# A change to a kernel

A Trainium2 kernel in raw Bass. Each change is traced through the code before it is run; then its result is given, and at the end why.

## The inputs

The reference program's inputs, by name, type and shape:

~~~text
x: float32 [64, 128, 256]
adj: float32 [128, 128]
L0_gnn_Wq: float32 [256, 256]
L0_gnn_Wk: float32 [256, 256]
L0_gnn_Wv: float32 [256, 256]
L1_gnn_w_qkv: float32 [256, 768]
L1_gnn_w_proj: float32 [256, 256]
L1_gnn_b_proj: float32 [256]
L1_gnn_ln_gamma: float32 [256]
L1_gnn_ln_beta: float32 [256]
~~~

## The kernel

This version passes the check below.

~~~python
import concourse.bass as bass
from concourse import mybir
from contextlib import ExitStack
def gnn_two_layer_kernel(nc, x, adj, wq0, wk0, wv0, w_qkv, w_proj, b_proj, gamma, beta, out):
    fp32 = mybir.dt.float32
    f32r = mybir.dt.float32r
    ALU = mybir.AluOpType
    ACT = mybir.ActivationFunctionType
    BATCH, N, D = x.shape
    H = 8
    HD = D // H
    S = 2
    C = D // 128
    R = 128 // HD
    J = S * C
    PAIRS = BATCH // S
    HALF = C * S * N // 2
    EPS = 1e-5
    SCALE = float(HD) ** -0.5
    MASKED = 1e30
    LOOP_FROM, LOOP_TO = 6, PAIRS - 2
    x_pairs = x.rearrange("(p s) n d -> p n s d", s=S)
    out_pairs = out.rearrange("(p s) n d -> p n s d", s=S)
    ctx = ExitStack()
    with ctx:
        def sb(name, shape, dt=fp32):
            return ctx.enter_context(nc.sbuf_tensor(name, shape, dt))
        def sem(name):
            return ctx.enter_context(nc.semaphore(name))
        wq0_sb = sb("wq0_sb", [128, C, D])
        wk0_sb = sb("wk0_sb", [128, C, D])
        wv0_sb = sb("wv0_sb", [128, C, D])
        wqkv_sb = sb("wqkv_sb", [128, C, 3 * D])
        wproj_sb = sb("wproj_sb", [128, C, D])
        adj_sb = sb("adj_sb", [N, N])
        bias_bc = sb("bias_bc", [128, D])
        bias2 = sb("bias2", [128, S, D])
        gamma_bc = sb("gamma_bc", [128, D])
        beta_bc = sb("beta_bc", [128, D])
        beta2 = sb("beta2", [128, S, D])
        ident = sb("ident", [128, 128])
        mask_sb = sb("mask_sb", [N, N])
        eps_c = sb("eps_c", [128, S])
        mhalf_c = sb("mhalf_c", [128, S])
        m_hi = sb("m_hi", [128, C, D], f32r)
        m_lo = sb("m_lo", [128, C, D], f32r)
        wu_hi = sb("wu_hi", [128, C, S, D + N], f32r)
        wu_lo = sb("wu_lo", [128, C, S, D + N], f32r)
        wqk_hi = sb("wqk_hi", [128, C, 2 * D], f32r)
        wqk_lo = sb("wqk_lo", [128, C, 2 * D], f32r)
        wv1_hi = sb("wv1_hi", [128, C, D], f32r)
        wv1_lo = sb("wv1_lo", [128, C, D], f32r)
        wp_hi = sb("wp_hi", [128, C, D], f32r)
        wp_lo = sb("wp_lo", [128, C, D], f32r)
        x_sb = [sb(f"x_sb{b}", [N, S, D]) for b in range(2)]
        xT_hi = sb("xT_hi", [128, C, S, N], f32r)
        xT_lo = sb("xT_lo", [128, C, S, N], f32r)
        v0_sb = sb("v0_sb", [N, S, D])
        relm = sb("relm", [N, S, N])
        sq_junk = sb("sq_junk", [N, S, N])
        ssq = sb("ssq", [N, S])
        rnorm = sb("rnorm", [N, S])
        y0 = sb("y0", [N, S, D])
        st0 = sb("st0", [N, S, 6])
        mv0 = sb("mv0", [N, S, 2])
        ve0 = sb("ve0", [N, S])
        rstd0 = sb("rstd0", [N, S])
        x1 = [sb(f"x1_{b}", [N, S, D]) for b in range(2)]
        x1b = [sb(f"x1b_{b}", [N, S, D]) for b in range(2)]
        x1T_hi = sb("x1T_hi", [128, C, S, N], f32r)
        x1T_lo = sb("x1T_lo", [128, C, S, N], f32r)
        qT = sb("qT", [128, C, S, N])
        kT = sb("kT", [128, C, S, N])
        v1 = [sb(f"v1_{b}", [N, S, D]) for b in range(2)]
        nmax = sb("nmax", [N, R, J])
        rsum = sb("rsum", [N, R, J])
        rinv = sb("rinv", [N, R, J])
        prob = [sb(f"prob{b}", [N, R, J, N]) for b in range(2)]
        pT = sb("pT", [N, R, J, N])
        oT_hi = sb("oT_hi", [128, S, C, N], f32r)
        oT_lo = sb("oT_lo", [128, S, C, N], f32r)
        o_sb = sb("o_sb", [N, S, D])
        ores = sb("ores", [N, S, D])
        og = sb("og", [N, S, D])
        y1 = sb("y1", [N, S, D])
        st1 = sb("st1", [N, S, 6])
        mv1 = sb("mv1", [N, S, 2])
        ve1 = sb("ve1", [N, S])
        rstd1 = sb("rstd1", [N, S])
        st2 = sb("st2", [N, S, 6])
        mv2 = sb("mv2", [N, S, 2])
        ve2 = sb("ve2", [N, S])
        rstd2 = sb("rstd2", [N, S])
        x2 = [sb(f"x2_{b}", [N, S, D]) for b in range(2)]
        score = [ctx.enter_context(nc.psum_tensor(f"score{r}", [128, J, N], fp32)) for r in range(R)]
        work = [ctx.enter_context(nc.psum_tensor(f"work{b}", [128, 512], fp32)) for b in range(4)]
        vr_bank, rt_bank, o0_bank = [work[2], work[3]], work[1], work[2]
        xT_bank, pT_bank = work[3], [work[0], work[0], work[1], work[2]]
        u_bank, ot_bank, x1T_bank, pr_bank = work[0], work[1], work[2], work[3]
        q_bank, k_bank, v1_bank = work[0], work[1], work[3]
        weights_loaded = sem("weights_loaded")
        ident_zeroed = sem("ident_zeroed")
        ident_ready = sem("ident_ready")
        pool_consts = sem("pool_consts")
        m_made = sem("m_made")
        wvT_made = sem("wvT_made")
        setup_step = sem("setup_step")
        setup_done = sem("setup_done")
        x_loaded = [sem(f"x_loaded{b}") for b in range(2)]
        x2_stored = [sem(f"x2_stored{b}") for b in range(2)]
        xT_made = sem("xT_made")
        u_made = sem("u_made")
        vr_made = [sem(f"vr_made{s}") for s in range(S)]
        rel_made = sem("rel_made")
        o0_made = sem("o0_made")
        x1T_made = sem("x1T_made")
        q_made = sem("q_made")
        k_made = sem("k_made")
        v1_made = sem("v1_made")
        scores_made = sem("scores_made")
        pT_made = [sem(f"pT_made{r}") for r in range(R)]
        oT_made = sem("oT_made")
        pr_made = sem("pr_made")
        xT_hi_done = sem("xT_hi_done")
        u_hi_done = sem("u_hi_done")
        v0_done = [sem(f"v0_done{s}") for s in range(S)]
        ssq_done = sem("ssq_done")
        x1T_hi_done = sem("x1T_hi_done")
        q_done = sem("q_done")
        k_done = sem("k_done")
        v1_done = sem("v1_done")
        exp_done = [sem(f"exp_done{r}") for r in range(R)]
        pT_done = [sem(f"pT_done{r}") for r in range(R)]
        oT_hi_done = sem("oT_hi_done")
        xT_lo_done = sem("xT_lo_done")
        u_lo_done = sem("u_lo_done")
        relm_done = [sem(f"relm_done{s}") for s in range(S)]
        y0_done = sem("y0_done")
        st0_done = sem("st0_done")
        mv0_done = sem("mv0_done")
        x1_done = sem("x1_done")
        x1T_lo_done = sem("x1T_lo_done")
        max_done = [sem(f"max_done{r}") for r in range(R)]
        rinv_done = [sem(f"rinv_done{r}") for r in range(R)]
        oT_lo_done = sem("oT_lo_done")
        o_done = sem("o_done")
        st1_done = sem("st1_done")
        mv1_done = sem("mv1_done")
        og_done = sem("og_done")
        y1_done = sem("y1_done")
        st2_done = sem("st2_done")
        mv2_done = sem("mv2_done")
        x2_done = sem("x2_done")
        rnorm_done = sem("rnorm_done")
        ve0_done = sem("ve0_done")
        rstd0_done = sem("rstd0_done")
        x1b_done = sem("x1b_done")
        prob_done = [sem(f"prob_done{r}") for r in range(R)]
        ores_done = sem("ores_done")
        ve1_done = sem("ve1_done")
        rstd1_done = sem("rstd1_done")
        ve2_done = sem("ve2_done")
        rstd2_done = sem("rstd2_done")
        def wait(eng, semaphore, count):
            if not (isinstance(count, int) and count <= 0):
                eng.wait_ge(semaphore, count)
        def counts(eng, t):
            kept = {}
            def count(c):
                if isinstance(t, int):
                    return min(t + c, PAIRS)
                if c not in kept:
                    kept[c] = eng.snap(t + c)
                return kept[c]
            return count
        def dma_count(eng, t, c, b):
            if isinstance(t, int):
                return 8 * (t + c - b) + 16
            return eng.snap(8 * t + (8 * (c - b) + 16))
        def run_steps(eng, step):
            for t in range(LOOP_FROM):
                step(t, t % 2)
            with eng.Fori(LOOP_FROM, LOOP_TO - 1, 2) as t:
                step(t, 0)
                step(t + 1, 1)
            for t in range(LOOP_TO, PAIRS + 3):
                step(t, t % 2)
        def present(t, c):
            return not isinstance(t, int) or 0 <= t + c < PAIRS
        block = ctx.enter_context(nc.Block())
        @block.sync
        def _(sp):
            for dst, src in ((adj_sb, adj),
                             (wq0_sb, wq0.rearrange("(c p) n -> p c n", p=128)),
                             (wk0_sb, wk0.rearrange("(c p) n -> p c n", p=128)),
                             (wv0_sb, wv0.rearrange("(c p) n -> p c n", p=128)),
                             (wqkv_sb, w_qkv.rearrange("(c p) n -> p c n", p=128)),
                             (wproj_sb, w_proj.rearrange("(c p) n -> p c n", p=128)),
                             (bias_bc, b_proj.rearrange("(a n) -> a n", a=1).to_broadcast([128, D])),
                             (gamma_bc, gamma.rearrange("(a n) -> a n", a=1).to_broadcast([128, D])),
                             (beta_bc, beta.rearrange("(a n) -> a n", a=1).to_broadcast([128, D]))):
                sp.dma_start(dst[:], src).then_inc(weights_loaded, 16)
            for b in range(2):
                sp.dma_start(x_sb[b][:], x_pairs[b]).then_inc(x_loaded[b], 16)
            def step(t, b):
                count = counts(sp, t)
                if present(t, 2):
                    wait(sp, y0_done, count(1))
                    sp.dma_start(x_sb[b][:], x_pairs[t + 2]).then_inc(x_loaded[b], 16)
                if present(t, -3):
                    wait(sp, x2_done, count(-2))
                    sp.dma_start(out_pairs[t - 3], x2[1 - b][:]).then_inc(x2_stored[1 - b], 16)
            run_steps(sp, step)
            for b in range(2):
                sp.wait_ge(x2_stored[b], 16 * PAIRS // 2)
        @block.gpsimd
        def _(pool):
            nc.gpsimd.memset(ident[:], 0.0).then_inc(ident_zeroed, 1)
            nc.gpsimd.memset(eps_c[:], EPS).then_inc(pool_consts, 1)
            nc.gpsimd.memset(mhalf_c[:], -0.5).then_inc(pool_consts, 1)
            pool.wait_ge(ident_zeroed, 1)
            nc.gpsimd.affine_select(out=ident[:], in_=ident[:], compare_op=ALU.not_equal, fill=1.0, base=0,
                                    pattern=[[-1, 128]], channel_multiplier=1).then_inc(ident_ready, 1)
            pool.wait_ge(pool_consts, 2)
            pool.wait_ge(setup_done, 1)
            def inv_sqrt(mv, ve, ve_done, rstd, rstd_done, mv_ready, value):
                wait(pool, mv_ready, value)
                nc.gpsimd.tensor_tensor(ve[:], mv[:, :, 1], eps_c[:], ALU.add).then_inc(ve_done, 1)
                wait(pool, ve_done, value)
                nc.gpsimd.tensor_tensor(rstd[:], ve[:], mhalf_c[:], ALU.pow).then_inc(rstd_done, 1)
            def step(t, b):
                count = counts(pool, t)
                A, B, CC = present(t, 0), present(t, -1), present(t, -2)
                def normalise(r):
                    wait(pool, rinv_done[r], count(0))
                    nc.gpsimd.tensor_tensor(prob[1 - b][:, r], prob[1 - b][:, r],
                                            rinv[:, r].unsqueeze(2).to_broadcast([N, J, N]),
                                            ALU.mult).then_inc(prob_done[r], 1)
                if B:
                    wait(pool, x1_done, count(0))
                    wait(pool, ores_done, count(-2))
                    nc.gpsimd.tensor_tensor(x1b[1 - b][:], x1[1 - b][:], beta2[:], ALU.add).then_inc(x1b_done, 1)
                if A:
                    wait(pool, ssq_done, count(1))
                    nc.gpsimd.tensor_tensor(rnorm[:], ssq[:], mhalf_c[:], ALU.pow).then_inc(rnorm_done, 1)
                if B:
                    normalise(0)
                if A:
                    inv_sqrt(mv0, ve0, ve0_done, rstd0, rstd0_done, mv0_done, count(1))
                if B:
                    normalise(1)
                    normalise(2)
                if CC:
                    wait(pool, o_done, count(-1))
                    nc.gpsimd.tensor_tensor(ores[:], o_sb[:], x1b[b][:], ALU.add).then_inc(ores_done, 1)
                    inv_sqrt(mv1, ve1, ve1_done, rstd1, rstd1_done, mv1_done, count(-1))
                if B:
                    normalise(3)
                if CC:
                    inv_sqrt(mv2, ve2, ve2_done, rstd2, rstd2_done, mv2_done, count(-1))
            run_steps(pool, step)
        @block.scalar
        def _(act):
            act.wait_ge(setup_done, 1)
            def copy_xT(count):
                wait(act, xT_made, count(2))
                nc.scalar.copy(xT_hi[:].rearrange("p c s n -> p (c s n)"), xT_bank[:]).then_inc(xT_hi_done, 1)
            def copy_u(count):
                wait(act, u_made, count(2))
                nc.scalar.copy(wu_hi[:, :, :, D:D + N],
                               u_bank[:].rearrange("p (c s n) -> p c s n", c=C, s=S)).then_inc(u_hi_done, 1)
            def step(t, b):
                count = counts(act, t)
                A, B, CC, NEXT = present(t, 0), present(t, -1), present(t, -2), present(t, 1)
                def copy_v0(s):
                    wait(act, relm_done[s], count(1))
                    wait(act, o0_made, count(0))
                    nc.scalar.copy(v0_sb[:, s], vr_bank[s][:, 0:D]).then_inc(v0_done[s], 1)
                def copy_pT(r):
                    wait(act, pT_made[r], count(-1))
                    wait(act, oT_made, count(-2))
                    nc.scalar.copy(pT[:, r].rearrange("p j n -> p (j n)"), pT_bank[r][:]).then_inc(pT_done[r], 1)
                def exps(r):
                    wait(act, max_done[r], count(0))
                    wait(act, pT_made[r], count(-2))
                    for j in range(J):
                        last = nc.scalar.activation(prob[1 - b][:, r, j], score[r][:, j], ACT.Exp,
                                                    bias=nmax[:, r, j:j + 1], scale=-1.0,
                                                    accum_out=rsum[:, r, j:j + 1])
                    last.then_inc(exp_done[r], 1)
                if B:
                    wait(act, v1_made, count(0))
                    wait(act, oT_made, count(-2))
                    nc.scalar.copy(v1[1 - b][:].rearrange("p s n -> p (s n)"), v1_bank[:]).then_inc(v1_done, 1)
                if A:
                    copy_v0(0)
                    copy_v0(1)
                    wait(act, rel_made, count(1))
                    for s in range(S):
                        last = nc.scalar.activation(sq_junk[:, s], rt_bank[:, s * N:(s + 1) * N], ACT.Square,
                                                    accum_out=ssq[:, s:s + 1])
                    last.then_inc(ssq_done, 1)
                if CC:
                    copy_pT(0)
                if B:
                    exps(0)
                if NEXT:
                    copy_xT(count)
                if CC:
                    copy_pT(1)
                    copy_pT(2)
                    copy_pT(3)
                if B:
                    exps(1)
                if NEXT:
                    copy_u(count)
                if CC:
                    wait(act, oT_made, count(-1))
                    wait(act, pr_made, count(-2))
                    nc.scalar.copy(oT_hi[:].rearrange("p s c n -> p (s c n)"), ot_bank[:]).then_inc(oT_hi_done, 1)
                if A:
                    wait(act, x1T_made, count(1))
                    nc.scalar.copy(x1T_hi[:].rearrange("p c s n -> p (c s n)"), x1T_bank[:]).then_inc(x1T_hi_done, 1)
                if B:
                    exps(2)
                    exps(3)
                if A:
                    wait(act, q_made, count(1))
                    nc.scalar.copy(qT[:].rearrange("p c s n -> p (c s n)"), q_bank[:]).then_inc(q_done, 1)
                    wait(act, k_made, count(1))
                    nc.scalar.copy(kT[:].rearrange("p c s n -> p (c s n)"), k_bank[:]).then_inc(k_done, 1)
            copy_xT(lambda c: 1)
            copy_u(lambda c: 1)
            run_steps(act, step)
        @block.vector
        def _(dve):
            steps = [0]
            def in_turn(instruction):
                steps[0] += 1
                instruction.then_inc(setup_step, 1)
                dve.wait_ge(setup_step, steps[0])
            def split(hi, lo, full):
                in_turn(nc.vector.tensor_copy(hi, full))
                in_turn(nc.vector.tensor_tensor(lo, full, hi.bitcast(fp32), ALU.subtract))
            dve.wait_ge(weights_loaded, 9 * 16)
            dve.wait_ge(ident_ready, 1)
            nc.vector.tensor_scalar(mask_sb[:], adj_sb[:], 0.0, MASKED, ALU.is_equal, ALU.mult)
            nc.vector.tensor_copy(bias2[:], bias_bc[:].unsqueeze(1).to_broadcast([128, S, D]))
            nc.vector.tensor_copy(beta2[:], beta_bc[:].unsqueeze(1).to_broadcast([128, S, D]))
            in_turn(nc.vector.tensor_scalar(wqkv_sb[:, :, 0:D], wqkv_sb[:, :, 0:D], -SCALE, None, ALU.mult))
            split(wqk_hi[:], wqk_lo[:], wqkv_sb[:, :, 0:2 * D])
            split(wv1_hi[:], wv1_lo[:], wqkv_sb[:, :, 2 * D:3 * D])
            split(wp_hi[:], wp_lo[:], wproj_sb[:])
            dve.wait_ge(m_made, 1)
            split(m_hi[:], m_lo[:], work[0][:].rearrange("p (c n) -> p c n", c=C))
            dve.wait_ge(wvT_made, 1)
            for s in range(S):
                split(wu_hi[:, :, s, 0:D], wu_lo[:, :, s, 0:D], work[1][:].rearrange("p (c n) -> p c n", c=C))
            nc.vector.memset(st0[:], 0.0).then_inc(setup_done, 1)
            def split_xT(value):
                wait(dve, xT_hi_done, value)
                nc.vector.tensor_tensor(xT_lo[:].rearrange("p c s n -> p (c s n)"), xT_bank[:],
                                        xT_hi[:].bitcast(fp32).rearrange("p c s n -> p (c s n)"),
                                        ALU.subtract).then_inc(xT_lo_done, 1)
            def split_u(value):
                wait(dve, u_hi_done, value)
                nc.vector.tensor_tensor(wu_lo[:, :, :, D:D + N],
                                        u_bank[:].rearrange("p (c s n) -> p c s n", c=C, s=S),
                                        wu_hi[:, :, :, D:D + N].bitcast(fp32), ALU.subtract).then_inc(u_lo_done, 1)
            split_xT(1)
            split_u(1)
            def step(t, b):
                count = counts(dve, t)
                def norm_stats(y, st, mv, st_done, mv_done, value):
                    for s in range(S):
                        last = nc.vector.bn_stats(st[:, s], y[:, s])
                    last.then_inc(st_done, 1)
                    dve.wait_ge(setup_done, 1)
                    wait(dve, st_done, value)
                    for s in range(S):
                        last = nc.vector.bn_aggr(mv[:, s], st[:, s])
                    last.then_inc(mv_done, 1)
                def maxes(r):
                    dve.wait_ge(setup_done, 1)
                    if r == 0:
                        wait(dve, scores_made, count(0))
                    wait(dve, exp_done[r], count(-1))
                    for j in range(J):
                        last = nc.vector.tensor_tensor_reduce(out=score[r][:, j], in0=score[r][:, j], in1=mask_sb[:],
                                                              scale=1.0, scalar=3e38, op0=ALU.add, op1=ALU.min,
                                                              accum_out=nmax[:, r, j:j + 1])
                    last.then_inc(max_done[r], 1)
                def inverses(r):
                    wait(dve, exp_done[r], count(0))
                    wait(dve, prob_done[r], count(-1))
                    nc.vector.reciprocal(rinv[:, r], rsum[:, r]).then_inc(rinv_done[r], 1)
                def mask_rel(s):
                    wait(dve, vr_made[s], count(1))
                    nc.vector.tensor_tensor(relm[:, s], vr_bank[s][:, D:D + N], adj_sb[:],
                                            ALU.mult).then_inc(relm_done[s], 1)
                A, B, CC, NEXT = present(t, 0), present(t, -1), present(t, -2), present(t, 1)
                if A:
                    mask_rel(0)
                if present(t, -3):
                    wait(dve, rstd2_done, count(-2))
                    wait(dve, x2_stored[1 - b], dma_count(dve, t, -5, 1 - b))
                    for s in range(S):
                        last = nc.vector.tensor_scalar(x2[1 - b][:, s], y1[:, s], mv2[:, s, 0:1], rstd2[:, s:s + 1],
                                                       ALU.subtract, ALU.mult)
                    last.then_inc(x2_done, 1)
                if B:
                    maxes(0)
                if A:
                    mask_rel(1)
                if B:
                    maxes(1)
                if A:
                    wait(dve, o0_made, count(1))
                    wait(dve, rnorm_done, count(1))
                    for s in range(S):
                        last = nc.vector.scalar_tensor_tensor(y0[:, s], o0_bank[:, s * D:(s + 1) * D], rnorm[:, s:s + 1],
                                                              x_sb[b][:, s], ALU.mult, ALU.add)
                    last.then_inc(y0_done, 1)
                    wait(dve, y0_done, count(1))
                    norm_stats(y0, st0, mv0, st0_done, mv0_done, count(1))
                if B:
                    inverses(0)
                    maxes(2)
                if NEXT:
                    split_xT(count(2))
                if B:
                    maxes(3)
                if A:
                    wait(dve, rstd0_done, count(1))
                    wait(dve, x1b_done, count(-1))
                    for s in range(S):
                        last = nc.vector.tensor_scalar(x1[b][:, s], y0[:, s], mv0[:, s, 0:1], rstd0[:, s:s + 1],
                                                       ALU.subtract, ALU.mult)
                    last.then_inc(x1_done, 1)
                if NEXT:
                    split_u(count(2))
                if B:
                    inverses(1)
                if CC:
                    wait(dve, oT_hi_done, count(-1))
                    nc.vector.tensor_tensor(oT_lo[:].rearrange("p s c n -> p (s c n)"), ot_bank[:],
                                            oT_hi[:].bitcast(fp32).rearrange("p s c n -> p (s c n)"),
                                            ALU.subtract).then_inc(oT_lo_done, 1)
                if A:
                    wait(dve, x1T_hi_done, count(1))
                    nc.vector.tensor_tensor(x1T_lo[:].rearrange("p c s n -> p (c s n)"), x1T_bank[:],
                                            x1T_hi[:].bitcast(fp32).rearrange("p c s n -> p (c s n)"),
                                            ALU.subtract).then_inc(x1T_lo_done, 1)
                if CC:
                    wait(dve, pr_made, count(-1))
                    wait(dve, ores_done, count(-2))
                    nc.vector.tensor_tensor(o_sb[:].rearrange("p s n -> p (s n)"), pr_bank[:],
                                            bias2[:].rearrange("p s n -> p (s n)"), ALU.add).then_inc(o_done, 1)
                if B:
                    inverses(2)
                if CC:
                    wait(dve, o_done, count(-1))
                    norm_stats(o_sb, st1, mv1, st1_done, mv1_done, count(-1))
                    wait(dve, mv1_done, count(-1))
                    for s in range(S):
                        last = nc.vector.scalar_tensor_tensor(og[:, s], o_sb[:, s], mv1[:, s, 0:1], gamma_bc[:],
                                                              ALU.subtract, ALU.mult)
                    last.then_inc(og_done, 1)
                if B:
                    inverses(3)
                if CC:
                    wait(dve, og_done, count(-1))
                    wait(dve, rstd1_done, count(-1))
                    wait(dve, ores_done, count(-1))
                    for s in range(S):
                        last = nc.vector.scalar_tensor_tensor(y1[:, s], og[:, s], rstd1[:, s:s + 1], ores[:, s],
                                                              ALU.mult, ALU.add)
                    last.then_inc(y1_done, 1)
                    wait(dve, y1_done, count(-1))
                    norm_stats(y1, st2, mv2, st2_done, mv2_done, count(-1))
            run_steps(dve, step)
        @block.tensor
        def _(pe):
            pe.wait_ge(weights_loaded, 9 * 16)
            pe.wait_ge(ident_ready, 1)
            for a in range(C):
                for e in range(C):
                    last = nc.tensor.matmul(work[0][:, a * D:(a + 1) * D], wq0_sb[:, e, a * 128:(a + 1) * 128],
                                            wk0_sb[:, e, :], start=(e == 0), stop=(e == C - 1))
            last.then_inc(m_made, 1)
            for c in range(C):
                for e in range(C):
                    last = nc.tensor.transpose(work[1][:, c * D + e * 128:c * D + (e + 1) * 128],
                                               wv0_sb[:, e, c * 128:(c + 1) * 128], ident[:])
            last.then_inc(wvT_made, 1)
            pe.wait_ge(setup_done, 1)
            def matmul_split(bank, passes, before_last=None):
                for n, (l, r) in enumerate(passes):
                    if n == 2 and before_last is not None:
                        before_last()
                    for c in range(C):
                        last = nc.tensor.matmul(bank, l(c), r(c), start=(n == 0 and c == 0),
                                                stop=(n == 2 and c == C - 1))
                return last
            def weights_times(bank, w_hi, w_lo, at, a_hi, a_lo, before_last=None):
                def weights(w):
                    return lambda c: w[:, c, at:at + 128]
                def tokens(a):
                    return lambda c: a[:, c].rearrange("p s n -> p (s n)")
                return matmul_split(bank, [(weights(w_hi), tokens(a_hi)), (weights(w_lo), tokens(a_hi)),
                                           (weights(w_hi), tokens(a_lo))], before_last)
            def transpose_x(src, bank, made):
                for c in range(C):
                    for s in range(S):
                        last = nc.tensor.transpose(bank[:, (c * S + s) * N:(c * S + s + 1) * N],
                                                   src[:, s, c * 128:(c + 1) * 128], ident[:])
                last.then_inc(made, 1)
            def project_u(count):
                wait(pe, xT_hi_done, count(2))
                for u in range(C):
                    last = weights_times(u_bank[:, u * S * N:(u + 1) * S * N], m_hi, m_lo, u * 128, xT_hi, xT_lo,
                                         lambda: wait(pe, xT_lo_done, count(2)) if u == 0 else None)
                last.then_inc(u_made, 1)
            pe.wait_ge(x_loaded[0], 16)
            transpose_x(x_sb[0], xT_bank, xT_made)
            project_u(lambda c: c - 1)
            def step(t, b):
                count = counts(pe, t)
                def scores(s, c):
                    j = s * C + c
                    for r in range(R):
                        last = nc.tensor.matmul(score[r][:, j], qT[HD * r:HD * (r + 1), c, s, :],
                                                kT[HD * r:HD * (r + 1), c, s, :], start=True, stop=True)
                    return last
                def transpose_probs(r):
                    wait(pe, prob_done[r], count(-1))
                    for j in range(J):
                        last = nc.tensor.transpose(pT_bank[r][:, j * N:(j + 1) * N], prob[b][:, r, j], ident[:])
                    last.then_inc(pT_made[r], 1)
                def values1(s):
                    if s == 0:
                        wait(pe, o_done, count(-2))
                        wait(pe, x1T_lo_done, count(0))
                    last = matmul_split(v1_bank[:, s * D:(s + 1) * D],
                                        [(lambda c: x1T_hi[:, c, s], lambda c: wv1_hi[:, c]),
                                         (lambda c: x1T_hi[:, c, s], lambda c: wv1_lo[:, c]),
                                         (lambda c: x1T_lo[:, c, s], lambda c: wv1_hi[:, c])])
                    if s == S - 1:
                        last.then_inc(v1_made, 1)
                def values_rel(s):
                    if s == 0:
                        wait(pe, u_hi_done, count(1))
                    else:
                        wait(pe, v1_done, count(0))
                    last = matmul_split(vr_bank[s][:, 0:D + N],
                                        [(lambda c: xT_hi[:, c, s], lambda c: wu_hi[:, c, s]),
                                         (lambda c: xT_lo[:, c, s], lambda c: wu_hi[:, c, s]),
                                         (lambda c: xT_hi[:, c, s], lambda c: wu_lo[:, c, s])],
                                        lambda: wait(pe, u_lo_done, count(1)) if s == 0 else None)
                    last.then_inc(vr_made[s], 1)
                A, B, CC, NEXT = present(t, 0), present(t, -1), present(t, -2), present(t, 1)
                if B:
                    values1(0)
                if A:
                    values_rel(0)
                if B:
                    for r in range(R):
                        wait(pe, exp_done[r], count(-1))
                    wait(pe, q_done, count(0))
                    wait(pe, k_done, count(0))
                    scores(0, 0)
                    scores(0, 1)
                    values1(1)
                    scores(1, 0)
                    scores(1, 1).then_inc(scores_made, 1)
                if A:
                    values_rel(1)
                if CC:
                    transpose_probs(0)
                if A:
                    for s in range(S):
                        wait(pe, relm_done[s], count(1))
                        last = nc.tensor.transpose(rt_bank[:, s * N:(s + 1) * N], relm[:, s], ident[:])
                    last.then_inc(rel_made, 1)
                    for s in range(S):
                        wait(pe, v0_done[s], count(1))
                        last = nc.tensor.matmul(o0_bank[:, s * D:(s + 1) * D], relm[:, s], v0_sb[:, s],
                                                start=True, stop=True)
                    last.then_inc(o0_made, 1)
                if NEXT:
                    wait(pe, x_loaded[1 - b], dma_count(pe, t, 1, 1 - b))
                    transpose_x(x_sb[1 - b], xT_bank, xT_made)
                if CC:
                    wait(pe, pT_done[0], count(-1))
                    transpose_probs(1)
                    wait(pe, ssq_done, count(1))
                    transpose_probs(2)
                    wait(pe, y0_done, count(1))
                    transpose_probs(3)
                if NEXT:
                    if CC:
                        wait(pe, pT_done[1], count(-1))
                    project_u(count)
                if CC:
                    for r in range(R):
                        wait(pe, pT_done[r], count(-1))
                    for s in range(S):
                        for c in range(C):
                            j = s * C + c
                            for r in range(R):
                                h = c * R + r
                                last = nc.tensor.matmul(ot_bank[HD * r:HD * (r + 1), j * N:(j + 1) * N],
                                                        v1[b][:, s, h * HD:(h + 1) * HD], pT[:, r, j],
                                                        start=True, stop=True)
                    last.then_inc(oT_made, 1)
                if A:
                    wait(pe, x1_done, count(1))
                    transpose_x(x1[b], x1T_bank, x1T_made)
                if CC:
                    wait(pe, oT_hi_done, count(-1))
                    wait(pe, xT_lo_done, count(2))
                    if not A:
                        wait(pe, v1_done, count(0))
                        wait(pe, o_done, count(-2))
                    for s in range(S):
                        last = matmul_split(pr_bank[:, s * D:(s + 1) * D],
                                            [(lambda c: oT_hi[:, s, c], lambda c: wp_hi[:, c]),
                                             (lambda c: oT_hi[:, s, c], lambda c: wp_lo[:, c]),
                                             (lambda c: oT_lo[:, s, c], lambda c: wp_hi[:, c])],
                                            lambda: wait(pe, oT_lo_done, count(-1)) if s == 0 else None)
                    last.then_inc(pr_made, 1)
                if A:
                    wait(pe, x1T_hi_done, count(1))
                    for part, bank, made in ((0, q_bank, q_made), (1, k_bank, k_made)):
                        if part == 0:
                            wait(pe, u_lo_done, count(2))
                        else:
                            wait(pe, oT_lo_done, count(-1))
                        for u in range(C):
                            last = weights_times(bank[:, u * S * N:(u + 1) * S * N], wqk_hi, wqk_lo,
                                                 part * D + u * 128, x1T_hi, x1T_lo,
                                                 lambda: wait(pe, x1T_lo_done, count(1)) if part + u == 0 else None)
                        last.then_inc(made, 1)
            run_steps(pe, step)
_INS = ['x', 'adj', 'L0_gnn_Wq', 'L0_gnn_Wk', 'L0_gnn_Wv', 'L1_gnn_w_qkv', 'L1_gnn_w_proj',
        'L1_gnn_b_proj', 'L1_gnn_ln_gamma', 'L1_gnn_ln_beta']
_OUTS = [((64, 128, 256), 'float32')]
def kernel(**inputs):
    import numpy as _np
    import concourse.bacc as _bacc
    from concourse import mybir as _mybir
    from concourse.bass_utils import run_bass_kernel_spmd as _run
    nc = _bacc.Bacc("TRN2", target_bir_lowering=False, num_devices=1)
    arrays, args = {}, []
    for name in _INS:
        a = _np.ascontiguousarray(inputs[name])
        arrays[f"in_{name}_dram"] = a
        args.append(nc.dram_tensor(f"in_{name}_dram", a.shape, _mybir.dt.from_np(a.dtype), kind="ExternalInput").ap())
    for i, (shape, dtype) in enumerate(_OUTS):
        dt = _mybir.dt.from_np(_np.dtype(dtype))
        args.append(nc.dram_tensor(f"out_{i}_dram", shape, dt, kind="ExternalOutput").ap())
    gnn_two_layer_kernel(nc, *args)
    r = _run(nc, [arrays], core_ids=[0])
    got = tuple(r.results[0][f"out_{i}_dram"] for i in range(len(_OUTS)))
    return got[0]
~~~

## The check

Each version is built for the chip and then run in the instruction-level simulator with its race detector on. The run must end, and the outputs must be finite and agree with the reference within bounds. A version can fail by a data race, a semaphore race, a deadlock, NaN or inf, wrong values, a read of memory that it has not written, or a refusal by the build. The simulator fills memory that was never written with NaN and refuses most reads of bytes that still belong to an earlier tile.

## Change 1, to the kernel above

~~~diff
--- before.py
+++ after.py
@@ -94,10 +94,10 @@
         x2 = [sb(f"x2_{b}", [N, S, D]) for b in range(2)]
         score = [ctx.enter_context(nc.psum_tensor(f"score{r}", [128, J, N], fp32)) for r in range(R)]
         work = [ctx.enter_context(nc.psum_tensor(f"work{b}", [128, 512], fp32)) for b in range(4)]
-        vr_bank, rt_bank, o0_bank = [work[2], work[3]], work[1], work[2]
-        xT_bank, pT_bank = work[3], [work[0], work[0], work[1], work[2]]
-        u_bank, ot_bank, x1T_bank, pr_bank = work[0], work[1], work[2], work[3]
-        q_bank, k_bank, v1_bank = work[0], work[1], work[3]
+        vr_bank, v1_bank, rt_bank = [work[0], work[1]], work[2], work[3]
+        o0_bank, xT_bank, pT_bank = work[0], work[1], [work[2], work[3], work[0], work[1]]
+        u_bank, ot_bank, x1T_bank, pr_bank = work[2], work[3], work[0], work[1]
+        q_bank, k_bank = work[2], work[3]
         weights_loaded = sem("weights_loaded")
         ident_zeroed = sem("ident_zeroed")
         ident_ready = sem("ident_ready")
@@ -231,11 +231,15 @@
             def step(t, b):
                 count = counts(pool, t)
                 A, B, CC = present(t, 0), present(t, -1), present(t, -2)
-                def normalise(r):
-                    wait(pool, rinv_done[r], count(0))
-                    nc.gpsimd.tensor_tensor(prob[1 - b][:, r], prob[1 - b][:, r],
-                                            rinv[:, r].unsqueeze(2).to_broadcast([N, J, N]),
+                def normalise(r, c):
+                    p = prob[(1 - b) if c == 0 else b]
+                    wait(pool, rinv_done[r], count(c))
+                    nc.gpsimd.tensor_tensor(p[:, r], p[:, r], rinv[:, r].unsqueeze(2).to_broadcast([N, J, N]),
                                             ALU.mult).then_inc(prob_done[r], 1)
+                if CC:
+                    normalise(R - 1, -1)
+                if present(t, -3):
+                    inv_sqrt(mv2, ve2, ve2_done, rstd2, rstd2_done, mv2_done, count(-2))
                 if B:
                     wait(pool, x1_done, count(0))
                     wait(pool, ores_done, count(-2))
@@ -243,21 +247,16 @@
                 if A:
                     wait(pool, ssq_done, count(1))
                     nc.gpsimd.tensor_tensor(rnorm[:], ssq[:], mhalf_c[:], ALU.pow).then_inc(rnorm_done, 1)
-                if B:
-                    normalise(0)
-                if A:
                     inv_sqrt(mv0, ve0, ve0_done, rstd0, rstd0_done, mv0_done, count(1))
                 if B:
-                    normalise(1)
-                    normalise(2)
+                    normalise(0, 0)
+                    normalise(1, 0)
                 if CC:
                     wait(pool, o_done, count(-1))
                     nc.gpsimd.tensor_tensor(ores[:], o_sb[:], x1b[b][:], ALU.add).then_inc(ores_done, 1)
                     inv_sqrt(mv1, ve1, ve1_done, rstd1, rstd1_done, mv1_done, count(-1))
                 if B:
-                    normalise(3)
-                if CC:
-                    inv_sqrt(mv2, ve2, ve2_done, rstd2, rstd2_done, mv2_done, count(-1))
+                    normalise(2, 0)
             run_steps(pool, step)
         @block.scalar
         def _(act):
@@ -288,28 +287,26 @@
                                                     bias=nmax[:, r, j:j + 1], scale=-1.0,
                                                     accum_out=rsum[:, r, j:j + 1])
                     last.then_inc(exp_done[r], 1)
+                if A:
+                    copy_v0(0)
+                    copy_v0(1)
                 if B:
                     wait(act, v1_made, count(0))
                     wait(act, oT_made, count(-2))
                     nc.scalar.copy(v1[1 - b][:].rearrange("p s n -> p (s n)"), v1_bank[:]).then_inc(v1_done, 1)
                 if A:
-                    copy_v0(0)
-                    copy_v0(1)
                     wait(act, rel_made, count(1))
                     for s in range(S):
                         last = nc.scalar.activation(sq_junk[:, s], rt_bank[:, s * N:(s + 1) * N], ACT.Square,
                                                     accum_out=ssq[:, s:s + 1])
                     last.then_inc(ssq_done, 1)
-                if CC:
-                    copy_pT(0)
-                if B:
-                    exps(0)
                 if NEXT:
                     copy_xT(count)
-                if CC:
-                    copy_pT(1)
-                    copy_pT(2)
-                    copy_pT(3)
+                if B:
+                    exps(0)
+                if CC:
+                    for r in range(R):
+                        copy_pT(r)
                 if B:
                     exps(1)
                 if NEXT:
@@ -323,10 +320,12 @@
                     nc.scalar.copy(x1T_hi[:].rearrange("p c s n -> p (c s n)"), x1T_bank[:]).then_inc(x1T_hi_done, 1)
                 if B:
                     exps(2)
-                    exps(3)
                 if A:
                     wait(act, q_made, count(1))
                     nc.scalar.copy(qT[:].rearrange("p c s n -> p (c s n)"), q_bank[:]).then_inc(q_done, 1)
+                if B:
+                    exps(3)
+                if A:
                     wait(act, k_made, count(1))
                     nc.scalar.copy(kT[:].rearrange("p c s n -> p (c s n)"), k_bank[:]).then_inc(k_done, 1)
             copy_xT(lambda c: 1)
@@ -384,36 +383,37 @@
                     dve.wait_ge(setup_done, 1)
                     if r == 0:
                         wait(dve, scores_made, count(0))
-                    wait(dve, exp_done[r], count(-1))
                     for j in range(J):
                         last = nc.vector.tensor_tensor_reduce(out=score[r][:, j], in0=score[r][:, j], in1=mask_sb[:],
                                                               scale=1.0, scalar=3e38, op0=ALU.add, op1=ALU.min,
                                                               accum_out=nmax[:, r, j:j + 1])
                     last.then_inc(max_done[r], 1)
-                def inverses(r):
-                    wait(dve, exp_done[r], count(0))
-                    wait(dve, prob_done[r], count(-1))
+                def inverses(r, c):
+                    wait(dve, exp_done[r], count(c))
+                    wait(dve, prob_done[r], count(c - 1))
                     nc.vector.reciprocal(rinv[:, r], rsum[:, r]).then_inc(rinv_done[r], 1)
                 def mask_rel(s):
                     wait(dve, vr_made[s], count(1))
                     nc.vector.tensor_tensor(relm[:, s], vr_bank[s][:, D:D + N], adj_sb[:],
                                             ALU.mult).then_inc(relm_done[s], 1)
                 A, B, CC, NEXT = present(t, 0), present(t, -1), present(t, -2), present(t, 1)
+                LAST = present(t, -3)
                 if A:
                     mask_rel(0)
-                if present(t, -3):
-                    wait(dve, rstd2_done, count(-2))
-                    wait(dve, x2_stored[1 - b], dma_count(dve, t, -5, 1 - b))
-                    for s in range(S):
-                        last = nc.vector.tensor_scalar(x2[1 - b][:, s], y1[:, s], mv2[:, s, 0:1], rstd2[:, s:s + 1],
-                                                       ALU.subtract, ALU.mult)
-                    last.then_inc(x2_done, 1)
+                    mask_rel(1)
+                if CC:
+                    inverses(R - 1, -1)
+                if LAST:
+                    wait(dve, rstd1_done, count(-2))
+                    wait(dve, ores_done, count(-2))
+                    for s in range(S):
+                        last = nc.vector.scalar_tensor_tensor(y1[:, s], og[:, s], rstd1[:, s:s + 1], ores[:, s],
+                                                              ALU.mult, ALU.add)
+                    last.then_inc(y1_done, 1)
+                    wait(dve, y1_done, count(-2))
+                    norm_stats(y1, st2, mv2, st2_done, mv2_done, count(-2))
                 if B:
                     maxes(0)
-                if A:
-                    mask_rel(1)
-                if B:
-                    maxes(1)
                 if A:
                     wait(dve, o0_made, count(1))
                     wait(dve, rnorm_done, count(1))
@@ -423,13 +423,10 @@
                     last.then_inc(y0_done, 1)
                     wait(dve, y0_done, count(1))
                     norm_stats(y0, st0, mv0, st0_done, mv0_done, count(1))
-                if B:
-                    inverses(0)
-                    maxes(2)
                 if NEXT:
                     split_xT(count(2))
                 if B:
-                    maxes(3)
+                    maxes(1)
                 if A:
                     wait(dve, rstd0_done, count(1))
                     wait(dve, x1b_done, count(-1))
@@ -437,10 +434,22 @@
                         last = nc.vector.tensor_scalar(x1[b][:, s], y0[:, s], mv0[:, s, 0:1], rstd0[:, s:s + 1],
                                                        ALU.subtract, ALU.mult)
                     last.then_inc(x1_done, 1)
+                if B:
+                    inverses(0, 0)
+                    maxes(2)
+                if LAST:
+                    wait(dve, rstd2_done, count(-2))
+                    wait(dve, x2_stored[1 - b], dma_count(dve, t, -5, 1 - b))
+                    for s in range(S):
+                        last = nc.vector.tensor_scalar(x2[1 - b][:, s], y1[:, s], mv2[:, s, 0:1], rstd2[:, s:s + 1],
+                                                       ALU.subtract, ALU.mult)
+                    last.then_inc(x2_done, 1)
+                if B:
+                    maxes(3)
                 if NEXT:
                     split_u(count(2))
                 if B:
-                    inverses(1)
+                    inverses(1, 0)
                 if CC:
                     wait(dve, oT_hi_done, count(-1))
                     nc.vector.tensor_tensor(oT_lo[:].rearrange("p s c n -> p (s c n)"), ot_bank[:],
@@ -456,9 +465,6 @@
                     wait(dve, ores_done, count(-2))
                     nc.vector.tensor_tensor(o_sb[:].rearrange("p s n -> p (s n)"), pr_bank[:],
                                             bias2[:].rearrange("p s n -> p (s n)"), ALU.add).then_inc(o_done, 1)
-                if B:
-                    inverses(2)
-                if CC:
                     wait(dve, o_done, count(-1))
                     norm_stats(o_sb, st1, mv1, st1_done, mv1_done, count(-1))
                     wait(dve, mv1_done, count(-1))
@@ -467,17 +473,7 @@
                                                               ALU.subtract, ALU.mult)
                     last.then_inc(og_done, 1)
                 if B:
-                    inverses(3)
-                if CC:
-                    wait(dve, og_done, count(-1))
-                    wait(dve, rstd1_done, count(-1))
-                    wait(dve, ores_done, count(-1))
-                    for s in range(S):
-                        last = nc.vector.scalar_tensor_tensor(y1[:, s], og[:, s], rstd1[:, s:s + 1], ores[:, s],
-                                                              ALU.mult, ALU.add)
-                    last.then_inc(y1_done, 1)
-                    wait(dve, y1_done, count(-1))
-                    norm_stats(y1, st2, mv2, st2_done, mv2_done, count(-1))
+                    inverses(2, 0)
             run_steps(dve, step)
         @block.tensor
         def _(pe):
@@ -538,9 +534,6 @@
                         last = nc.tensor.transpose(pT_bank[r][:, j * N:(j + 1) * N], prob[b][:, r, j], ident[:])
                     last.then_inc(pT_made[r], 1)
                 def values1(s):
-                    if s == 0:
-                        wait(pe, o_done, count(-2))
-                        wait(pe, x1T_lo_done, count(0))
                     last = matmul_split(v1_bank[:, s * D:(s + 1) * D],
                                         [(lambda c: x1T_hi[:, c, s], lambda c: wv1_hi[:, c]),
                                          (lambda c: x1T_hi[:, c, s], lambda c: wv1_lo[:, c]),
@@ -551,7 +544,7 @@
                     if s == 0:
                         wait(pe, u_hi_done, count(1))
                     else:
-                        wait(pe, v1_done, count(0))
+                        wait(pe, o_done, count(-2))
                     last = matmul_split(vr_bank[s][:, 0:D + N],
                                         [(lambda c: xT_hi[:, c, s], lambda c: wu_hi[:, c, s]),
                                          (lambda c: xT_lo[:, c, s], lambda c: wu_hi[:, c, s]),
@@ -559,10 +552,9 @@
                                         lambda: wait(pe, u_lo_done, count(1)) if s == 0 else None)
                     last.then_inc(vr_made[s], 1)
                 A, B, CC, NEXT = present(t, 0), present(t, -1), present(t, -2), present(t, 1)
-                if B:
-                    values1(0)
                 if A:
                     values_rel(0)
+                    values_rel(1)
                 if B:
                     for r in range(R):
                         wait(pe, exp_done[r], count(-1))
@@ -570,18 +562,17 @@
                     wait(pe, k_done, count(0))
                     scores(0, 0)
                     scores(0, 1)
+                    values1(0)
                     values1(1)
-                    scores(1, 0)
-                    scores(1, 1).then_inc(scores_made, 1)
-                if A:
-                    values_rel(1)
-                if CC:
-                    transpose_probs(0)
                 if A:
                     for s in range(S):
                         wait(pe, relm_done[s], count(1))
                         last = nc.tensor.transpose(rt_bank[:, s * N:(s + 1) * N], relm[:, s], ident[:])
                     last.then_inc(rel_made, 1)
+                if B:
+                    scores(1, 0)
+                    scores(1, 1).then_inc(scores_made, 1)
+                if A:
                     for s in range(S):
                         wait(pe, v0_done[s], count(1))
                         last = nc.tensor.matmul(o0_bank[:, s * D:(s + 1) * D], relm[:, s], v0_sb[:, s],
@@ -591,15 +582,21 @@
                     wait(pe, x_loaded[1 - b], dma_count(pe, t, 1, 1 - b))
                     transpose_x(x_sb[1 - b], xT_bank, xT_made)
                 if CC:
-                    wait(pe, pT_done[0], count(-1))
+                    wait(pe, v1_done, count(0))
+                    transpose_probs(0)
+                    wait(pe, ssq_done, count(1))
                     transpose_probs(1)
-                    wait(pe, ssq_done, count(1))
+                    wait(pe, y0_done, count(1))
                     transpose_probs(2)
-                    wait(pe, y0_done, count(1))
+                    wait(pe, xT_lo_done, count(2))
+                    if not A:
+                        wait(pe, o_done, count(-2))
                     transpose_probs(3)
                 if NEXT:
                     if CC:
-                        wait(pe, pT_done[1], count(-1))
+                        wait(pe, pT_done[0], count(-1))
+                    elif B:
+                        wait(pe, v1_done, count(0))
                     project_u(count)
                 if CC:
                     for r in range(R):
@@ -618,10 +615,6 @@
                     transpose_x(x1[b], x1T_bank, x1T_made)
                 if CC:
                     wait(pe, oT_hi_done, count(-1))
-                    wait(pe, xT_lo_done, count(2))
-                    if not A:
-                        wait(pe, v1_done, count(0))
-                        wait(pe, o_done, count(-2))
                     for s in range(S):
                         last = matmul_split(pr_bank[:, s * D:(s + 1) * D],
                                             [(lambda c: oT_hi[:, s, c], lambda c: wp_hi[:, c]),
~~~

### Trace

**Step 1. The diff, hunk by hunk.**
- Banks: work0 = vr[0], o0, pT[2], x1T. work1 = vr[1], xT, pT[3], pr. work2 = v1, pT[0], u, q. work3 = rt, pT[1], ot, k.
- Pool: `normalise(r, c)`; r=3 is deferred one step on `prob[b]`; the mv2 `inv_sqrt` is deferred with `count(-2)`.
- ACT: v0 copies come first, then v1, Square, xT, `exps(0)`, the four pT copies; `exps(3)` falls between the qT and kT copies.
- DVE helpers: `maxes` loses the `exp_done` wait; `inverses(r, c)`.
- DVE order: both `mask_rel`, `inverses(3,-1)`, then y1 and its stats move to the next step (LAST); x2 moves later; the old y1 block goes, with its waits on `og_done`, `rstd1_done`, `ores_done`.
- PE: `values1` loses two waits, `values_rel(1)` gains `o_done count(-2)`, scores are split around values1 and rt, the pT waits change, `project_u` gains an `elif B`, and pr loses its waits.

**Step 2. work0 and work1.** PE at step t writes vr[0], vr[1], o0, xT, pT2, pT3, x1T, pr.
- vr[0] follows x1T(t-1). Its readers finished, because q(t-1) waited `x1T_lo_done count(1)`.
- vr[1] follows pr(t-1), whose read gives o_done = t-2; `wait(pe, o_done, count(-2))` is t-2. At t=1 the previous use is xT(0), covered by `xT_lo_done` in `project_u`. At t=0 the prologue does the same.
- o0 and xT follow the `relm_done` and `v0_done` waits for both s.
- pT2 waits `y0_done`. pT3 waits `xT_lo_done count(2)`, which is 32 at t=31; the total is 1+31 = 32. At t=32, `not A`, `o_done` 30 equals what pr(31) yields.
- x1T and pr follow all `pT_done` waits. For t<2, x1T follows o0 through `x1_done`.

No bank conflict here.

**Step 3. work2 and work3.** Order: v1, rt, pT0, pT1, u, ot, q, k.
- v1 follows q(t-1) and rt follows k(t-1): `q_done` and `k_done count(0)` precede `scores(0, 0)`. At t=0 there is neither.
- pT0 waits `v1_done count(0)`; at t=33 that is min(33,32)=32, and pT0(32) was drained by the `pT_done` waits.
- pT1 waits `ssq_done`. u waits `pT_done[0]`, or `v1_done` at t=1; at t=0, `u_lo_done` was met inside `values_rel(0)`.
- ot follows `pT_done[1]`; q waits `u_lo_done count(2)`; k waits `oT_lo_done`. For t<2, k is behind `x1_done`, through rnorm and ssq.

The accumulation groups stay sequential per bank, so no `first_mm` clears another's open group.

**Step 4. Removed waits in `values1` and `maxes`.** Who orders x1T_lo? PE waited for it in q(t-1), value t. Who orders nmax and score against exps(t-1)? `scores_made count(0)` comes after PE's `exp_done[r] count(-1)` waits for all r, and `maxes(0)` runs first. Both close.

**Step 5. Deferred r=3.** At t=2: `inverses(3,-1)` waits exp_done[3]>=1 (met by step 1) and prob_done[3]>=0. Pool waits rinv_done[3]>=1 and uses prob[0], which exps at t=1 wrote as prob[1-1]. PE waits prob_done[3]>=1. At t=33 the values are 32, 31, 32. rsum[:,3] is overwritten by exps(3) of the same step, behind `max_done[3]`, issued after the reciprocal. prob[1-b] is reused behind `pT_made[3] count(-2)` = t-2, met at t-1.

**Step 6. Could it deadlock?** PE pT3 needs normalise(3), which is first on Pool and needs an early DVE reciprocal. The mv2 `inv_sqrt` needs LAST's stats, ahead of `maxes(0)`. LAST's y1 needs rstd1 and ores from step t-1. ACT's xT copy precedes `exps(0)`, and DVE's `split_xT` comes after y0. u needs `xT_lo_done` and the ACT pT0 copy, all ahead of `copy_u`. exps(3) needs `maxes(3)`, which needs rstd2 and an old store. No cycle appears; SP's counts match x2_done = t-2.

**Step 7. The moved y1.** Operands at step t (t>=3): `og`, `rstd1`, `ores`. The waits are `rstd1_done count(-2)` and `ores_done count(-2)`, both t-2, produced at t-1. WAR: ores is rewritten by Pool only after this step's `o_done`, later on DVE. x2 reads y1 behind `rstd2_done`. Those hold.

What orders the read of `og` after its write? The last write is at step t-1: `last.then_inc(og_done, 1)`. The old line `wait(dve, og_done, count(-1))` is gone, and no other wait on `og_done` remains. Is there a chain instead?
- `rstd1_done` comes from Pool waiting `mv1_done`; mv1 precedes og.
- `ores_done` comes from `o_done`, before og.
- `vr_made` for `mask_rel` depends on `u_lo_done` and `o_done count(-2)`, both before og.
- `inverses(3,-1)` waits `exp_done[3]` of t-1 (behind `max_done[3]`, before og) and an old prob_done[3].

None depends on og or on any later DVE instruction, so every wait can be met while og is in flight.

**Step 8. Does program order on DVE suffice?** The Trainium skill's VectorE page says the DRAIN does not make a same-engine read-after-write safe, while in its measurement one intervening DVE op hid the stale read. At t=3, `inverses(2, 0)`, two mask_rel and a reciprocal intervene. At t=34, A, B and CC are false and step 33 has no B: the order is og s=0, og s=1, y1 s=0, y1 s=1. The only spacing is one sibling op per slice and the Pool latency of rstd1. That may keep the values right, but it is no semaphore order. The printed code waits for every other DVE read-after-write (among the waits: `y0_done`, `st_done`, `y1_done`, `mv1_done`, `o_done`), even where a sibling op intervenes. A detector that asks for a completed wait sees `og` written and read unordered, first at t=3.

**Step 9. Remaining.** No SBUF or PSUM growth; each operand is on its former engine, and Pool touches only SBUF. v1 and pT reuse keep the `oT_made count(-2)` waits. Semaphores each keep one incrementing engine.

**Step 10. Weighing.** Banks, counts and deadlock close. What remains is the `og` read whose `og_done` wait vanished when y1 moved. It is met on every schedule from t=3. The forecast is a data race on `og`; the doubt is whether the detector accepts in-order DVE execution as ordering.

Verdict before the run: it fails with a data race (chance of passing: 35 in 100).

### Result

The version failed with a data race.

~~~text
RaceCondition: Single-core race (core 0)
READ(og) without proper synchronization with prior op WRITE(og) which is DVE instruction #135, but this READ is only synchronized with DVE instructions through #134.
Prior Instruction I-1224 : DVE TensorScalarPtr wait:S[mv1_done]>=1 out=[dt.float32@og_set:[[512, 128], [1, 256]]] in=[dt.float32@o_sb_set:[[512, 128], [1, 256]], dt.float32@mv1_set:[[4, 128], [1, 1]], dt.float32@gamma_bc_set:[[256, 128], [1, 256]]] op0=AluOpType.subtract reverse0=False op1=AluOpType.mult reverse1=False apply_transpose=False is_tensor_scalar_addr=False is_scalar_tensor_tensor=True is_tensor_tensor_scan=False negate_second_output=False 
Current Instruction I-1238 : DVE TensorScalarPtr wait:S[ores_done]>=1 out=[dt.float32@y1_set:[[512, 128], [1, 256]]] in=[dt.float32@og_set:[[512, 128], [1, 256]], dt.float32@rstd1_set:[[2, 128], [1, 1]], dt.float32@ores_set:[[512, 128], [1, 256]]] op0=AluOpType.mult reverse0=False op1=AluOpType.add reverse1=False apply_transpose=False is_tensor_scalar_addr=False is_scalar_tensor_tensor=True is_tensor_tensor_scan=False negate_second_output=False 
~~~

## Trying a fix

Step 7 found it: DVE #135, I-1224, writes `og`, and I-1238 reads it for `y1`, synchronized only through #134. The moved block lost the `og_done` wait. The repair must restore it with `count(-2)`, since the write now lies one step earlier.

~~~diff
--- before.py
+++ after.py
@@ -405,4 +405,5 @@
                     inverses(R - 1, -1)
                 if LAST:
+                    wait(dve, og_done, count(-2))
                     wait(dve, rstd1_done, count(-2))
                     wait(dve, ores_done, count(-2))
~~~

At step t the last `og` write has raised `og_done` to t-2: 1 at t=3 and 32 at t=34. The wait covers both slices, since `last` carries the increment and follows the first slice on DVE. It cannot deadlock, because that increment precedes it on the same queue and needs nothing later. The banks, deferred r=3 and removed waits close on a recount, so the main doubt is a second race hidden behind this one. Chance of passing: 90 in 100.

The patched version passed the check.

The pass confirms that the `og_done` wait orders the moved read of `og`, and no second race showed. It was not run on a chip. The patch cures the fault: `count(-2)` covers both slices, because the increment rides on the last `og` instruction. Every move of the change stays; DVE only gives up starting y1 while `og` is still in flight. The code shows no other place to mend.

## Why change 1 failed

The deciding rule comes from the message: the detector wants a met wait or an explicit drain before a read of what an earlier instruction wrote, even on one engine. Before the change, `wait(dve, og_done, count(-1))` stood in front of the same read.

Chip harm is unclear. In the measurement on the Trainium skill's VectorE page, one intervening DVE op removed the stale read, and here at least one always intervenes; that is a measurement, not a guarantee.

The trace in hindsight. The forecast was right, and step 7 decided it. Recounting step 8 confirms four intervening instructions at t=3 and one sibling per slice at t=34.

A false entry stands in step 1: "pr loses its waits". It loses `xT_lo_done`, `v1_done` and `o_done`; `wait(pe, oT_hi_done, count(-1))` stays, as does the `oT_lo_done` wait. Step 2 says that vr[1] follows pr(t-1) and excepts t=0 and t=1; at t=2 there is no pr(1) either, and the `xT_lo_done` wait in `project_u` covers that case too. Its entry on o0 is too wide: the first slice of o0 is issued before the `v0_done[1]` wait, which is harmless because vr[1] lies in another bank. Step 8 counts the Pool latency of `rstd1` as spacing, but that Pool work starts from `mv1_done`, beside the `og` writes, so nothing fixes that any of it falls after them.

The result settles step 10's doubt: for the detector, in-order issue on DVE does not order a read after a write. The first run stopped at this race; the patched version ran to the end, so the check found nothing against the bank, count and deadlock reasoning of steps 2 to 6.

To carry over. When a block moves in a raw Bass kernel, match each operand it reads against a wait that covers its last writer, same-engine writers included; a wait on something computed earlier from the same source does not stand in for it.
